# A change to a kernel

A Trainium2 kernel in raw Bass. Each change is traced through the code before it is run; then its result is given, and at the end why.

## The inputs

From the reference program:

~~~python
kernel_name = 'mk_xattn_ffn_d1_seqx_r8_38d9ca'
~~~

The reference program's inputs, by name, type and shape:

~~~text
x: float32 [8, 256, 256]
ctx_2048: float32 [8, 1601, 256]
L0_xattn_W_fc: float32 [256, 256]
L0_xattn_b_fc: float32 [256]
L0_xattn_W_q: float32 [256, 256]
L0_xattn_b_q: float32 [256]
L0_xattn_W_k: float32 [256, 256]
L0_xattn_b_k: float32 [256]
L0_xattn_W_v: float32 [256, 256, 1, 1]
L0_xattn_b_v: float32 [256]
L0_ffn_gate_w: float32 [256, 8]
L0_ffn_base_gate_up: float32 [256, 1024]
L0_ffn_base_down: float32 [512, 256]
L0_ffn_expert_gate_up: float32 [8, 256, 1024]
L0_ffn_expert_down: float32 [8, 512, 256]
~~~

## The kernel

This version passes the check below.

~~~python
from contextlib import ExitStack
import concourse.bass as bass
from concourse import mybir
F32 = mybir.dt.float32
F32R = mybir.dt.float32r
ALU = mybir.AluOpType
ACT = mybir.ActivationFunctionType
AX = mybir.AxisListType
P = 128
B = 8
NQ = 256
NK = 1601
D = 256
KC = D // P
H = 16
DH = D // H
PAIRS = H // 2
EPS = 1e-5
QT = NQ // P
KT = -(-NK // P)
VS = DH + 1
VW = H * VS + 32 - VS
CHUNKS = [(0, NQ)] + [(o, 256) for o in range(0, NK - 65, 256)] + [(NK - 66, 66)]
NCH = len(CHUNKS)
RANGES = [(0, 402), (402, 400), (802, 400), (NK - 400, 400)]
HQ = H * QT
GROUPS = 4
STEPS = GROUPS * KT
def side_order():
    chunk = [("turn", 0), ("fc", 0), ("resid", 0), ("fc", 1), ("proj", 0)]
    for c in range(2, NCH):
        chunk += [("fc", c), ("proj", c - 1), ("val", c - 1)]
    chunk += [("proj", NCH - 1), ("val", NCH - 1)]
    score = [("score", n) for n in range(len(RANGES) * HQ)]
    need = [next(c for c in range(1, NCH) if min(CHUNKS[c][0] + CHUNKS[c][1], NK) >= o + w) for o, w in RANGES]
    steps = [[] for _ in range(STEPS)]
    done, nc_, ns_ = {}, 0, 0
    for s in range(STEPS - 3):
        while nc_ < len(chunk) and nc_ <= s * 0.9:
            steps[s].append(chunk[nc_])
            done[chunk[nc_]] = s
            nc_ += 1
        left = STEPS - 4 - s
        quota = -(-(len(score) - ns_) // max(left, 1)) if s >= 10 else 0
        quota = min(quota, 4)
        for _ in range(quota):
            if ns_ < len(score) and s >= done.get(("proj", need[ns_ // HQ]), STEPS) + 3:
                steps[s].append(score[ns_])
                ns_ += 1
    assert nc_ == len(chunk) and ns_ == len(score), (nc_, ns_)
    steps[STEPS - 2].append(("turnmax", 0))
    return steps
SIDE = side_order()
UNITS = [u for step in SIDE for u in step]
NU = len(UNITS)
UNIT_AT = {u: n for n, u in enumerate(UNITS)}
assert NU % 2 == 0
FIRST_UNIT = [sum(len(x) for x in SIDE[:s]) for s in range(STEPS + 1)]
STACK_DMAS = {c: 24 if c == 0 else 12 for c in range(NCH)}
STACK_SUM = [16 * sum(STACK_DMAS[i] for i in range(c)) for c in range(NCH + 1)]
def key_tile(kt):
    k0 = kt * P
    c = min(1 + k0 // 256, NCH - 1)
    return c, k0 - CHUNKS[c][0], min(P, NK - k0)
def setup(nc, t, x, weights, w_q, b_v):
    with ExitStack() as tmp:
        wraw = tmp.enter_context(nc.sbuf_tensor("wraw", [P, 3, KC, D], F32))
        xall = tmp.enter_context(nc.sbuf_tensor("xall", [P, B * QT, D], F32))
        stats = tmp.enter_context(nc.sbuf_tensor("stats", [P, B * QT, 6], F32))
        mv = tmp.enter_context(nc.sbuf_tensor("mv", [P, B * QT, 2], F32))
        half = tmp.enter_context(nc.sbuf_tensor("half", [P, B * QT], F32))
        vare = tmp.enter_context(nc.sbuf_tensor("vare", [P, B * QT], F32))
        w_in = [tmp.enter_context(nc.semaphore(f"w_in{i}")) for i in range(3)]
        x_all_in = tmp.enter_context(nc.semaphore("x_all_in"))
        small_in = tmp.enter_context(nc.semaphore("small_in"))
        w_hi_done = tmp.enter_context(nc.semaphore("w_hi_done"))
        w_lo_done = tmp.enter_context(nc.semaphore("w_lo_done"))
        stats_done = tmp.enter_context(nc.semaphore("stats_done"))
        var_done = tmp.enter_context(nc.semaphore("var_done"))
        rstd_done = tmp.enter_context(nc.semaphore("rstd_done"))
        set_done = tmp.enter_context(nc.semaphore("set_done"))
        ones_done = tmp.enter_context(nc.semaphore("ones_done"))
        with nc.Block() as block:
            @block.sync
            def _(sp):
                sp.dma_start(xall[:, :, :], x.rearrange("b (t p) d -> p (b t) d", p=P)).then_inc(x_all_in, 16)
                for i, w in enumerate(weights):
                    sp.dma_start(wraw[:, i, :, :], w.rearrange("(c p) n -> p c n", p=P)).then_inc(w_in[i], 16)
                for i, bias in enumerate(t.bias_in):
                    sp.dma_start(t.bias[:, i, :], bias.rearrange("(c p) -> p c", p=P),
                                 allow_slow_non_contiguous=True).then_inc(small_in, 16)
                sp.dma_start(t.bv[:, :], b_v.partition_broadcast(P)).then_inc(small_in, 16)
                sp.dma_start(t.wq[:, :, :], w_q.rearrange("(c p) n -> p c n", p=P)).then_inc(small_in, 16)
                sp.wait_ge(small_in, 16 * (len(t.bias_in) + 2))
            @block.gpsimd
            def _(pool):
                pool.memset(t.ident[:, :], 0.0).then_inc(set_done, 1)
                pool.memset(half[:, :], -0.5).then_inc(set_done, 1)
                pool.wait_ge(set_done, 1)
                pool.affine_select(out=t.ident[:, :], in_=t.ident[:, :], compare_op=ALU.not_equal, fill=1.0,
                                   base=0, pattern=[[-1, P]], channel_multiplier=1).then_inc(set_done, 1)
                for par in range(2):
                    pool.wait_ge(set_done, 3 + 3 * par)
                    pool.memset(t.qst[par][:, :, :].bitcast(F32), 0.0).then_inc(set_done, 1)
                    pool.wait_ge(set_done, 4 + 3 * par)
                    pool.memset(t.kst[par][96:97, :, :].bitcast(F32), 1.0).then_inc(set_done, 1)
                    pool.wait_ge(set_done, 5 + 3 * par)
                    pool.memset(t.v[par][:, :, :], 1.0).then_inc(set_done, 1)
                pool.wait_ge(var_done, 1)
                pool.wait_ge(set_done, 2)
                pool.tensor_tensor(t.rstd[:, :], vare[:, :], half[:, :], ALU.pow).then_inc(rstd_done, 1)
                pool.wait_ge(rstd_done, 1)
                pool.wait_ge(set_done, 9)
            @block.vector
            def _(dve):
                dve.wait_ge(x_all_in, 16)
                for i in range(B * QT):
                    dve.bn_stats(stats[:, i, :], xall[:, i, :]).then_inc(stats_done, 1)
                dve.wait_ge(stats_done, B * QT)
                for i in range(B * QT):
                    dve.bn_aggr(mv[:, i, :], stats[:, i, :]).then_inc(stats_done, 1)
                dve.wait_ge(stats_done, 2 * B * QT)
                dve.tensor_scalar(vare[:, :], mv[:, :, 1], EPS, None, ALU.add).then_inc(var_done, 1)
                dve.tensor_copy(t.mean[:, :], mv[:, :, 0]).then_inc(var_done, 1)
                for i in range(3):
                    dve.wait_ge(w_hi_done, i + 1)
                    dve.tensor_tensor(t.wlo[:, i, :, :], wraw[:, i, :, :], t.whi[:, i, :, :].bitcast(F32),
                                      ALU.subtract).then_inc(w_lo_done, 1)
                dve.wait_ge(w_lo_done, 3)
                dve.wait_ge(var_done, 2)
            @block.scalar
            def _(act):
                for i in range(3):
                    act.wait_ge(w_in[i], 16)
                    act.activation(t.whi[:, i, :, :], wraw[:, i, :, :], ACT.Copy).then_inc(w_hi_done, 1)
def attention(nc, t, x, ctx_t, x1):
    with ExitStack() as ctx:
        def sb(name, shape, dt):
            return ctx.enter_context(nc.sbuf_tensor(name, shape, dt))
        def sem(name):
            return ctx.enter_context(nc.semaphore(name))
        raw = sb("raw", [P, KC, 256], F32)
        chi = sb("chi", [P, KC, 256], F32R)
        clo = sb("clo", [P, KC, 256], F32R)
        fc = sb("fc", [P, KC, 256], F32)
        fhi = sb("fhi", [P, KC, 256], F32R)
        flo = sb("flo", [P, KC, 256], F32R)
        phi = sb("phi", [P, KC, 256], F32R)
        plo = sb("plo", [P, KC, 256], F32R)
        xn = fc
        res = [sb(f"res{i}", [P, QT, D], F32) for i in range(2)]
        prob = [sb(f"prob{i}", [P, 4 * NQ], F32) for i in range(2)]
        accsb = sb("accsb", [P, NQ], F32)
        att = accsb[:, 0:P].rearrange("p (q j d) -> p q j d", q=QT, d=DH)
        rec = sb("rec", [P, QT, 4], F32)
        mx = sb("mx", [P, HQ, len(RANGES)], F32)
        mxr = sb("mxr", [P, HQ], F32)
        mrow = sb("mrow", [HQ, P], F32R)
        st = [ctx.enter_context(nc.psum_tensor(f"st{i}", [P, 4 * NQ], F32)) for i in range(2)]
        acc = [ctx.enter_context(nc.psum_tensor(f"acc{i}", [P, 512], F32)) for i in range(2)]
        side = [ctx.enter_context(nc.psum_tensor(f"side{i}", [P, 512], F32)) for i in range(2)]
        side_full = sem("side_full")
        side_free = [sem("side_free0"), sem("side_free1")]
        raw_in = sem("raw_in")
        x_in = sem("x_in")
        xn_done = sem("xn_done")
        xb_done = sem("xb_done")
        hi_c = sem("hi_c")
        lo_c = sem("lo_c")
        hi_f = sem("hi_f")
        lo_f = sem("lo_f")
        phi_done = sem("phi_done")
        stack_in = sem("stack_in")
        row_in = sem("row_in")
        mx_done = sem("mx_done")
        st_full = sem("st_full")
        exp_done = sem("exp_done")
        pv_done = sem("pv_done")
        acc_out = sem("acc_out")
        ot_full = sem("ot_full")
        rec_done = sem("rec_done")
        norm_done = sem("norm_done")
        x1_ready = sem("x1_ready")
        x1_out = sem("x1_out")
        def after(eng, s, value, first):
            if not first:
                eng.wait_ge(s, value)
        def unit_full(eng, b, n):
            eng.wait_ge(side_full, b * NU + n + 1)
        def unit_out(eng, b, n):
            eng.wait_ge(side_free[n % 2], b * (NU // 2) + n // 2 + 1)
        def pe_unit(pe, b, par, n, first):
            kind, c = UNITS[n]
            bank = side[n % 2]
            after(pe, side_free[n % 2], b * (NU // 2) + n // 2, first and n < 2)
            if kind == "turn":
                pe.wait_ge(xn_done, QT * b + QT)
                for k in range(KC):
                    for q in range(QT):
                        mm = pe.transpose(bank[:, (k * QT + q) * P:(k * QT + q + 1) * P],
                                          xn[:, q, k * P:(k + 1) * P], t.ident[:, :])
            elif kind == "resid":
                unit_out(pe, b, UNIT_AT["fc", 0])
                for q in range(QT):
                    for k in range(KC):
                        mm = pe.transpose(bank[:, q * D + k * P:q * D + (k + 1) * P],
                                          fc[:, k, q * P:(q + 1) * P], t.ident[:, :])
            elif kind == "proj" and c == 0:
                for m in range(KC):
                    for k in range(KC):
                        mm = pe.matmul(bank[:, m * 256:m * 256 + NQ], t.wq[:, k, m * P:(m + 1) * P], fc[:, k, :],
                                       start=(k == 0), stop=(k == KC - 1))
            elif kind in ("fc", "proj"):
                w = CHUNKS[c][1]
                if kind == "fc":
                    pe.wait_ge(lo_c, NCH * b + c + 1)
                    wi, hi, lo = 0, chi, clo
                else:
                    pe.wait_ge(lo_f, (NCH - 1) * b + c)
                    wi, hi, lo = 1, fhi, flo
                for m in range(KC):
                    i = 0
                    for k in range(KC):
                        for wt, mov in ((t.whi, hi), (t.whi, lo), (t.wlo, hi)):
                            mm = pe.matmul(bank[:, m * 256:m * 256 + w], wt[:, wi, k, m * P:(m + 1) * P],
                                           mov[:, k, 0:w], start=(i == 0), stop=(i == 3 * KC - 1))
                            i += 1
            elif kind == "val":
                pe.wait_ge(lo_f, (NCH - 1) * b + c)
                tiles = [kt for kt in range(KT) if key_tile(kt)[0] == c]
                for j, kt in enumerate(tiles):
                    _, o, rows = key_tile(kt)
                    i = 0
                    for k in range(KC):
                        for a, wt in ((fhi, t.whi), (fhi, t.wlo), (flo, t.whi)):
                            mm = pe.matmul(bank[0:rows, j * D:(j + 1) * D], a[:, k, o:o + rows],
                                           wt[:, 2, k, :], start=(i == 0), stop=(i == 3 * KC - 1))
                            i += 1
            elif kind == "score":
                r, hq = divmod(c, HQ)
                if hq == 0:
                    o, w = RANGES[r]
                    last = next(i for i in range(1, NCH) if min(CHUNKS[i][0] + CHUNKS[i][1], NK) >= o + w)
                    pe.wait_ge(stack_in, b * STACK_SUM[NCH] + STACK_SUM[last + 1])
                o, w = RANGES[r]
                mm = pe.matmul(bank[:, 0:w], t.qst[par][0:96, hq // 4, (hq % 4) * P:(hq % 4 + 1) * P],
                               t.kst[par][0:96, hq // 4, o:o + w], start=True, stop=True)
            else:
                pe.wait_ge(mx_done, b + 1)
                mm = pe.transpose(bank[0:HQ, 0:P], mxr[:, :], t.ident[:, :])
            mm.then_inc(side_full, 1)
        def act_chunk_high(act, c):
            w = CHUNKS[c][1]
            act.activation(chi[:, :, 0:w], raw[:, :, 0:w], ACT.Copy).then_inc(hi_c, 1)
        def act_fc_high(act, b, c):
            w = CHUNKS[c][1]
            unit_out(act, b, UNIT_AT["fc", c])
            act.activation(fhi[:, :, 0:w], fc[:, :, 0:w], ACT.Copy).then_inc(hi_f, 1)
        def act_unit(act, b, par, n, first):
            kind, c = UNITS[n]
            bank = side[n % 2]
            if kind in ("resid", "score"):
                return
            unit_full(act, b, n)
            if kind == "turn":
                after(act, lo_c, NCH * b, first)
                act.activation(raw[:, :, :], bank[:, :].rearrange("p (k q) -> p k q", k=KC),
                               ACT.Copy).then_inc(side_free[n % 2], 1)
                unit_out(act, b, n)
                act_chunk_high(act, 0)
            elif kind == "fc":
                w = CHUNKS[c][1]
                if c == 1:
                    unit_full(act, b, UNIT_AT["proj", 0])
                else:
                    after(act, lo_f, (NCH - 1) * b + max(c - 1, 0), first and c == 0)
                for m in range(KC):
                    op = act.activation(fc[:, m, 0:w], bank[:, m * 256:m * 256 + w], ACT.Relu,
                                        bias=t.bias[:, 0, m:m + 1])
                op.then_inc(side_free[n % 2], 1)
                if c + 1 < NCH:
                    act.wait_ge(raw_in, 16 * ((NCH - 1) * b + c + 1))
                    act_chunk_high(act, c + 1)
                if c == 1:
                    act_fc_high(act, b, 1)
            elif kind == "proj":
                w = CHUNKS[c][1]
                after(act, stack_in, b * STACK_SUM[NCH] + STACK_SUM[c], first and c == 0)
                for m in range(KC):
                    op = act.activation(phi[:, m, 0:w], bank[:, m * 256:m * 256 + w], ACT.Identity,
                                        bias=t.bias[:, 1 if c == 0 else 2, m:m + 1])
                op.then_inc(phi_done, 1)
            elif kind == "val":
                tiles = [kt for kt in range(KT) if key_tile(kt)[0] == c]
                rows = key_tile(tiles[0])[2]
                k = len(tiles)
                dst = t.v[par][0:rows, tiles[0]:tiles[0] + k, 0:H * VS].rearrange("p k (h s) -> p k h s", s=VS)
                act.activation(dst[:, :, :, 0:DH],
                               bank[0:rows, 0:k * D].rearrange("p (k h s) -> p k h s", k=k, s=DH),
                               ACT.Copy).then_inc(side_free[n % 2], 1)
                if c + 1 < NCH:
                    act_fc_high(act, b, c + 1)
            else:
                after(act, row_in, 16 * b, first)
                act.activation(mrow[:, :], bank[0:HQ, 0:P], ACT.Copy, scale=-1.0).then_inc(side_free[n % 2], 1)
        def dve_unit(dve, b, par, n):
            kind, c = UNITS[n]
            bank = side[n % 2]
            if kind == "resid":
                unit_full(dve, b, n)
                dve.wait_ge(xb_done, b + 1)
                dve.tensor_tensor(res[par][:, :, :], bank[:, :].rearrange("p (q d) -> p q d", q=QT),
                                  res[par][:, :, :], ALU.add).then_inc(side_free[n % 2], 1)
            elif kind == "proj":
                w = CHUNKS[c][1]
                dve.wait_ge(phi_done, NCH * b + c + 1)
                for m in range(KC):
                    op = dve.scalar_tensor_tensor(plo[:, m, 0:w], in0=bank[:, m * 256:m * 256 + w],
                                                  scalar=t.bias[:, 1 if c == 0 else 2, m:m + 1],
                                                  in1=phi[:, m, 0:w].bitcast(F32), op0=ALU.add, op1=ALU.subtract)
                op.then_inc(side_free[n % 2], 1)
            elif kind == "score":
                r, hq = divmod(c, HQ)
                unit_full(dve, b, n)
                dve.tensor_reduce(mx[:, hq, r:r + 1], bank[:, 0:RANGES[r][1]], AX.X, ALU.max)\
                   .then_inc(side_free[n % 2], 1)
                if c == len(RANGES) * HQ - 1:
                    unit_out(dve, b, n)
                    unit_out(dve, b, n - 1)
                    dve.tensor_reduce(mxr[:, :], mx[:, :, :], AX.X, ALU.max).then_inc(mx_done, 1)
        def dve_normalise_input(dve, b, par):
            dve.wait_ge(x_in, 16 * (b + 1))
            for q in range(QT):
                mean, rstd = t.mean[:, bass.ds(QT * b + q, 1)], t.rstd[:, bass.ds(QT * b + q, 1)]
                dve.tensor_scalar(xn[:, q, :], res[par][:, q, :], mean, rstd, ALU.subtract, ALU.mult).then_inc(xn_done, 1)
        def pool_side(pool, b, par, first):
            def low_chunk(c):
                w = CHUNKS[c][1]
                pool.wait_ge(hi_c, NCH * b + c + 1)
                pool.tensor_tensor(clo[:, :, 0:w], raw[:, :, 0:w], chi[:, :, 0:w].bitcast(F32),
                                   ALU.subtract).then_inc(lo_c, 1)
            def low_fc(c):
                w = CHUNKS[c][1]
                pool.wait_ge(hi_f, (NCH - 1) * b + c)
                pool.tensor_tensor(flo[:, :, 0:w], fc[:, :, 0:w], fhi[:, :, 0:w].bitcast(F32),
                                   ALU.subtract).then_inc(lo_f, 1)
            pool.wait_ge(xn_done, QT * (b + 1))
            for q in range(QT):
                op = pool.tensor_tensor(res[par][:, q, :], res[par][:, q, :], t.bv[:, :], ALU.add)
            op.then_inc(xb_done, 1)
            low_chunk(0)
            for c in range(NCH):
                if c + 1 < NCH:
                    low_chunk(c + 1)
                if c > 0:
                    low_fc(c)
        def sp_load_x(sp, b, par, first):
            after(sp, x1_out, 16 * (b - 1), first)
            sp.dma_start(res[par][:, :, :], x[b].rearrange("(t p) d -> p t d", p=P)).then_inc(x_in, 16)
        def sp_side(sp, b, par):
            for c in range(1, NCH):
                o, w = CHUNKS[c]
                sp.wait_ge(lo_c, NCH * b + c)
                sp.dma_start(raw[:, :, 0:w], ctx_t[b].rearrange("(k p) n -> p k n", p=P)[:, :, o:o + w])\
                  .then_inc(raw_in, 16)
                if c >= 2:
                    sp_stack(sp, b, par, c - 2)
            sp_stack(sp, b, par, NCH - 2)
            sp_stack(sp, b, par, NCH - 1)
            unit_out(sp, b, UNIT_AT["turnmax", 0])
            sp.dma_start(t.qst[par][96:97, :, :].rearrange("p a n -> p (a n)").bitcast(F32),
                         mrow[:, :].bitcast(F32)).then_inc(row_in, 16)
        def sp_stack(sp, b, par, c):
            unit_out(sp, b, UNIT_AT["proj", c])
            for g in range(3):
                for p in range(4):
                    if c == 0:
                        part = (phi, phi, plo)[g]
                        for j in range(2):
                            dst = t.qst[par][32 * g + 16 * j:32 * g + 16 * j + 16, p::4, j * NQ:(j + 1) * NQ]
                            src = part[32 * p + 16 * j:32 * p + 16 * j + 16, :, 0:NQ]
                            sp.dma_start(dst.bitcast(F32), src.bitcast(F32)).then_inc(stack_in, 16)
                    else:
                        o, w = CHUNKS[c]
                        lead = max(CHUNKS[c - 1][0] + CHUNKS[c - 1][1] - o, 0) if c > 1 else 0
                        part = (phi, plo, phi)[g]
                        dst = t.kst[par][32 * g:32 * g + 32, p::4, o + lead:o + w]
                        src = part[32 * p:32 * p + 32, :, lead:w]
                        sp.dma_start(dst.bitcast(F32), src.bitcast(F32)).then_inc(stack_in, 16)
        def pe_scores(pe, b, par, s, first):
            g, kt = divmod(s, KT)
            rows = key_tile(kt)[2]
            if s == 0:
                pe.wait_ge(row_in, 16 * (b + 1))
            after(pe, exp_done, STEPS * b + s - 1, first and s < 2)
            for i in range(2):
                mm = pe.matmul(st[s % 2][0:rows, i * 2 * NQ:(i + 1) * 2 * NQ],
                               t.kst[par][0:97, 2 * g + i, kt * P:kt * P + rows],
                               t.qst[par][0:97, 2 * g + i, :], start=True, stop=True)
            mm.then_inc(st_full, 1)
        def pe_values(pe, b, par, s, first):
            g, kt = divmod(s, KT)
            rows = key_tile(kt)[2]
            pe.wait_ge(exp_done, STEPS * b + s + 1)
            if kt == 0:
                after(pe, norm_done, GROUPS * b + g - 1, first and g < 2)
            for j in range(4):
                h = 4 * g + j
                mm = pe.matmul(acc[g % 2][32 * j:32 * j + 32, 0:NQ], t.v[par][0:rows, kt, VS * h:VS * h + 32],
                               prob[s % 2][0:rows, j * NQ:(j + 1) * NQ], start=(kt == 0), stop=(kt == KT - 1))
            mm.then_inc(pv_done, 1)
        def pe_turn_out(pe, b, g):
            pe.wait_ge(acc_out, GROUPS * b + g + 1)
            for q in range(QT):
                mm = pe.transpose(acc[g % 2][:, NQ + q * P:NQ + (q + 1) * P], accsb[:, q * P:(q + 1) * P],
                                  t.ident[:, :])
            mm.then_inc(ot_full, 1)
        def dve_acc_out(dve, b, g, first):
            dve.wait_ge(pv_done, STEPS * b + KT * (g + 1))
            after(dve, ot_full, GROUPS * b + g, first and g == 0)
            after(dve, x1_ready, GROUPS * b + g, first and g == 0)
            dve.tensor_copy(accsb[:, :], acc[g % 2][:, 0:NQ]).then_inc(acc_out, 1)
        def dve_normalise(dve, b, par, g):
            dve.wait_ge(ot_full, GROUPS * b + g + 1)
            o = acc[g % 2][:, NQ:2 * NQ].rearrange("p (q j s) -> p q j s", q=QT, s=32)
            dve.reciprocal(rec[:, :, :], o[:, :, :, DH]).then_inc(rec_done, 1)
            dve.wait_ge(rec_done, GROUPS * b + g + 1)
            dve.tensor_tensor(att, o[:, :, :, 0:DH],
                              rec[:, :, :].unsqueeze(3).broadcast_to([P, QT, 4, DH]),
                              ALU.mult).then_inc(norm_done, 1)
            dve.wait_ge(norm_done, GROUPS * b + g + 1)
            r = res[par][:, :, g * 4 * DH:(g + 1) * 4 * DH]
            dve.tensor_tensor(r, r, att.rearrange("p q j s -> p q (j s)"), ALU.add)\
               .then_inc(x1_ready, 1)
        def sp_store(sp, b, par):
            sp.wait_ge(x1_ready, GROUPS * (b + 1))
            sp.dma_start(x1[b].rearrange("(t p) d -> p t d", p=P), res[par][:, :, :]).then_inc(x1_out, 16)
        def batches(eng, body):
            body(0, 0, True, False)
            with eng.Fori(0, B // 2 - 1) as i:
                body(2 * i + 1, 1, False, False)
                body(2 * i + 2, 0, False, False)
            body(B - 1, 1, False, True)
        with nc.Block() as block:
            @block.sync
            def _(sp):
                def body(b, par, first, last):
                    if not last:
                        sp_load_x(sp, b + 1, 1 - par, first)
                        sp_side(sp, b + 1, 1 - par)
                    sp_store(sp, b, par)
                sp_load_x(sp, 0, 0, True)
                sp_side(sp, 0, 0)
                batches(sp, body)
                sp.wait_ge(x1_out, 16 * B)
            @block.gpsimd
            def _(pool):
                pool_side(pool, 0, 0, True)
                with pool.Fori(0, B // 2 - 1) as i:
                    pool_side(pool, 2 * i + 1, 1, False)
                    pool_side(pool, 2 * i + 2, 0, False)
                pool_side(pool, B - 1, 1, False)
            @block.scalar
            def _(act):
                def body(b, par, first, last):
                    for s in range(STEPS):
                        rows = key_tile(s % KT)[2]
                        act.wait_ge(st_full, STEPS * b + s + 1)
                        if not (first and s < 2):
                            act.wait_ge(pv_done, STEPS * b + s - 1)
                        act.activation(prob[s % 2][0:rows, :], st[s % 2][0:rows, :], ACT.Exp,
                                       scale=float(DH) ** -0.5).then_inc(exp_done, 1)
                        if not last:
                            for n in range(FIRST_UNIT[s], FIRST_UNIT[s + 1]):
                                act_unit(act, b + 1, 1 - par, n, False)
                for n in range(NU):
                    act_unit(act, 0, 0, n, True)
                batches(act, body)
            @block.vector
            def _(dve):
                def body(b, par, first, last):
                    if not last:
                        dve_normalise_input(dve, b + 1, 1 - par)
                    for s in range(STEPS):
                        g, kt = divmod(s, KT)
                        if kt == 1 and g > 0:
                            dve_acc_out(dve, b, g - 1, first)
                        if kt == 3 and g > 0:
                            dve_normalise(dve, b, par, g - 1)
                        if not last:
                            for n in range(FIRST_UNIT[s], FIRST_UNIT[s + 1]):
                                dve_unit(dve, b + 1, 1 - par, n)
                    dve_acc_out(dve, b, GROUPS - 1, first)
                    dve_normalise(dve, b, par, GROUPS - 1)
                dve_normalise_input(dve, 0, 0)
                for n in range(NU):
                    dve_unit(dve, 0, 0, n)
                batches(dve, body)
            @block.tensor
            def _(pe):
                def body(b, par, first, last):
                    for s in range(STEPS):
                        g, kt = divmod(s, KT)
                        pe_scores(pe, b, par, s, first)
                        lo, hi = FIRST_UNIT[s], FIRST_UNIT[s + 1]
                        mid = (lo + hi) // 2
                        if not last:
                            for n in range(lo, mid):
                                pe_unit(pe, b + 1, 1 - par, n, False)
                        if s > 0:
                            pe_values(pe, b, par, s - 1, first)
                        if kt == 2 and g > 0:
                            pe_turn_out(pe, b, g - 1)
                        if not last:
                            for n in range(mid, hi):
                                pe_unit(pe, b + 1, 1 - par, n, False)
                    pe_values(pe, b, par, STEPS - 1, first)
                    pe_turn_out(pe, b, GROUPS - 1)
                for n in range(NU):
                    pe_unit(pe, 0, 0, n, True)
                batches(pe, body)
I = 512
E = 8
FT = I // P
T = B * NQ // P
TW = 512
TC = B * NQ // TW
def ffn(nc, ident, x1, gate_w, gate_up, down, out):
    with ExitStack() as ctx:
        def sb(name, shape, dt):
            return ctx.enter_context(nc.sbuf_tensor(name, shape, dt))
        def sem(name):
            return ctx.enter_context(nc.semaphore(name))
        y = sb("y", [P, T, D], F32)
        stats = sb("stats2", [P, T, 6], F32)
        mv = sb("mv2", [P, T, 2], F32)
        vare = sb("vare2", [P, T], F32)
        half = sb("half2", [P, T], F32)
        rstd = sb("rstd2", [P, T], F32)
        xn = sb("xn2", [P, 2, D], F32)
        xnt = sb("xnt", [P, KC, T * P], F32)
        gw = sb("gw", [P, KC, E], F32)
        lt = sb("lt", [E, T * P], F32)
        top = sb("top", [P, T], F32)
        ex = sb("ex", [P, T, E], F32)
        pr = sb("pr", [P, T, E], F32)
        beats = sb("beats", [P, T, E, E], F32)
        rank = sb("rank", [P, T, E], F32)
        comb = sb("comb", [P, T, E + 1], F32)
        wgu = [sb(f"wgu{i}", [P, KC, 2 * I], F32) for i in range(2)]
        wdn = [sb(f"wdn{i}", [P, FT, D], F32) for i in range(2)]
        sil = [sb(f"sil{i}", [P, TW], F32) for i in range(2)]
        h = [sb(f"h{i}", [P, FT, TW], F32) for i in range(2)]
        pg = [ctx.enter_context(nc.psum_tensor(f"pg{i}", [P, TW], F32)) for i in range(2)]
        pu = [ctx.enter_context(nc.psum_tensor(f"pu{i}", [P, TW], F32)) for i in range(2)]
        py = [ctx.enter_context(nc.psum_tensor(f"py{i}", [P, D], F32)) for i in range(4)]
        y_in = sem("y_in")
        gw_in = sem("gw_in")
        w_in = [sem("ew_in0"), sem("ew_in1")]
        out_done = sem("out_done")
        st_done = sem("st_done")
        v_done = sem("v_done")
        half_done = sem("half_done")
        r_done = sem("r_done")
        n_done = sem("n_done")
        turned = sem("turned")
        xnt_done = sem("xnt_done")
        logit_full = sem("logit_full")
        lt_done = sem("lt_done")
        lt_turned = sem("lt_turned")
        chain = sem("chain")
        sub_done = sem("sub_done")
        exp_done = sem("gate_exp_done")
        comb_done = sem("comb_done")
        g_full = sem("g_full")
        sil_done = sem("sil_done")
        h_done = sem("h_done")
        y_full = sem("y_full")
        y_done = sem("y_done")
        def after(eng, s, value, first):
            if not first:
                eng.wait_ge(s, value)
        def experts(eng, body):
            body(0, 0, True)
            body(1, 1, False)
            with eng.Fori(1, E // 2) as i:
                body(2 * i, 0, False)
                body(2 * i + 1, 1, False)
            body(E, 0, False)
        with nc.Block() as block:
            @block.sync
            def _(sp):
                sp.dma_start(y[:, :, :], x1.rearrange("b (t p) d -> p (b t) d", p=P)).then_inc(y_in, 16)
                sp.dma_start(gw[:, :, :], gate_w.rearrange("(k p) e -> p k e", p=P)).then_inc(gw_in, 16)
                def load(e, par, first):
                    after(sp, y_full, T * (e - 1), first)
                    sp.dma_start(wgu[par][:, :, :], gate_up[e].rearrange("(k p) n -> p k n", p=P))\
                      .then_inc(w_in[par], 16)
                    sp.dma_start(wdn[par][:, :, :], down[e].rearrange("(k p) n -> p k n", p=P))\
                      .then_inc(w_in[par], 16)
                load(0, 0, True)
                load(1, 1, True)
                with sp.Fori(1, E // 2) as i:
                    load(2 * i, 0, False)
                    load(2 * i + 1, 1, False)
                load(E, 0, False)
                sp.wait_ge(y_done, (E + 1) * T)
                sp.dma_start(out.rearrange("b (t p) d -> p (b t) d", p=P), y[:, :, :]).then_inc(out_done, 16)
                sp.wait_ge(out_done, 16)
            @block.gpsimd
            def _(pool):
                pool.memset(half[:, :], -0.5).then_inc(half_done, 1)
                pool.memset(comb[:, :, E:E + 1], 1.0).then_inc(half_done, 1)
                pool.wait_ge(half_done, 1)
                pool.wait_ge(v_done, 1)
                pool.tensor_tensor(rstd[:, :], vare[:, :], half[:, :], ALU.pow).then_inc(r_done, 1)
            @block.vector
            def _(dve):
                links = [0]
                def link(op):
                    links[0] += 1
                    op.then_inc(chain, 1)
                    dve.wait_ge(chain, links[0])
                dve.wait_ge(y_in, 16)
                for i in range(T):
                    dve.bn_stats(stats[:, i, :], y[:, i, :]).then_inc(st_done, 1)
                dve.wait_ge(st_done, T)
                for i in range(T):
                    dve.bn_aggr(mv[:, i, :], stats[:, i, :]).then_inc(st_done, 1)
                dve.wait_ge(st_done, 2 * T)
                dve.tensor_scalar(vare[:, :], mv[:, :, 1], EPS, None, ALU.add).then_inc(v_done, 1)
                dve.wait_ge(r_done, 1)
                for i in range(T):
                    if i >= 2:
                        dve.wait_ge(turned, i - 1)
                    dve.tensor_scalar(xn[:, i % 2, :], y[:, i, :], mv[:, i, 0:1], rstd[:, i:i + 1],
                                      ALU.subtract, ALU.mult).then_inc(n_done, 1)
                dve.wait_ge(lt_turned, 1)
                logits = pg[0][:, 0:T * E].rearrange("p (t e) -> p t e", e=E)
                link(dve.tensor_reduce(top[:, :], logits, AX.X, ALU.max))
                dve.tensor_tensor(ex[:, :, :], logits, top[:, :].unsqueeze(2).broadcast_to([P, T, E]),
                                  ALU.subtract).then_inc(sub_done, 1)
                dve.wait_ge(exp_done, 1)
                link(dve.tensor_reduce(top[:, :], ex[:, :, :], AX.X, ALU.add))
                link(dve.reciprocal(top[:, :], top[:, :]))
                link(dve.tensor_tensor(pr[:, :, :], ex[:, :, :], top[:, :].unsqueeze(2).broadcast_to([P, T, E]),
                                       ALU.mult))
                for e in range(E):
                    if e > 0:
                        dve.tensor_tensor(beats[:, :, e, 0:e], pr[:, :, e:e + 1].broadcast_to([P, T, e]),
                                          pr[:, :, 0:e], ALU.is_gt)
                    op = dve.tensor_tensor(beats[:, :, e, e:E], pr[:, :, e:e + 1].broadcast_to([P, T, E - e]),
                                           pr[:, :, e:E], ALU.is_ge)
                link(op)
                link(dve.tensor_reduce(rank[:, :, :], beats[:, :, :, :].rearrange("p t a b -> p t b a"), AX.X,
                                       ALU.add))
                link(dve.scalar_tensor_tensor(comb[:, :, 0:E], in0=rank[:, :, :], scalar=2.5, in1=pr[:, :, :],
                                              op0=ALU.is_lt, op1=ALU.mult))
                link(dve.tensor_reduce(top[:, :], comb[:, :, 0:E], AX.X, ALU.add))
                link(dve.reciprocal(top[:, :], top[:, :]))
                link(dve.tensor_tensor(comb[:, :, 0:E], comb[:, :, 0:E],
                                       top[:, :].unsqueeze(2).broadcast_to([P, T, E]), ALU.mult))
                dve.wait_ge(half_done, 2)
                def body(e, par, first):
                    for c in range(TC):
                        n = TC * e + c
                        for f in range(FT):
                            dve.wait_ge(sil_done, FT * n + f + 1)
                            if f == 0:
                                after(dve, y_full, 4 * (n - 1), first and c < 2)
                            dve.tensor_tensor(h[c % 2][:, f, :], sil[f % 2][:, :], pu[f % 2][:, :],
                                              ALU.mult).then_inc(h_done, 1)
                        for q in range(4):
                            t = 4 * c + q
                            dve.wait_ge(y_full, 4 * n + q + 1)
                            w = comb[:, t, :][:, bass.ds(e, 1)]
                            dve.scalar_tensor_tensor(y[:, t, :], in0=py[q][:, :], scalar=w, in1=y[:, t, :],
                                                     op0=ALU.mult, op1=ALU.add).then_inc(y_done, 1)
                experts(dve, body)
            @block.scalar
            def _(act):
                for i in range(T):
                    act.wait_ge(turned, i + 1)
                    act.activation(xnt[:, :, i * P:(i + 1) * P],
                                   py[i % 4][:, :].rearrange("p (k q) -> p k q", k=KC), ACT.Copy)\
                       .then_inc(xnt_done, 1)
                for c in range(TC):
                    act.wait_ge(logit_full, c + 1)
                    act.activation(lt[:, c * TW:(c + 1) * TW], pu[c % 2][0:E, :], ACT.Copy).then_inc(lt_done, 1)
                act.wait_ge(sub_done, 1)
                act.activation(ex[:, :, :], ex[:, :, :], ACT.Exp).then_inc(exp_done, 1)
                def body(e, par, first):
                    for c in range(TC):
                        n = TC * e + c
                        for f in range(FT):
                            act.wait_ge(g_full, FT * n + f + 1)
                            after(act, h_done, FT * n + f - 1, first and c == 0 and f < 2)
                            act.activation(sil[f % 2][:, :], pg[f % 2][:, :], ACT.Silu).then_inc(sil_done, 1)
                experts(act, body)
            @block.tensor
            def _(pe):
                for i in range(T):
                    pe.wait_ge(n_done, i + 1)
                    if i >= 4:
                        pe.wait_ge(xnt_done, i - 3)
                    for k in range(KC):
                        mm = pe.transpose(py[i % 4][:, k * P:(k + 1) * P], xn[:, i % 2, k * P:(k + 1) * P],
                                          ident[:, :])
                    mm.then_inc(turned, 1)
                pe.wait_ge(gw_in, 16)
                pe.wait_ge(xnt_done, T)
                for c in range(TC):
                    if c >= 2:
                        pe.wait_ge(lt_done, c - 1)
                    for k in range(KC):
                        mm = pe.matmul(pu[c % 2][0:E, :], gw[:, k, :], xnt[:, k, c * TW:(c + 1) * TW],
                                       start=(k == 0), stop=(k == KC - 1))
                    mm.then_inc(logit_full, 1)
                pe.wait_ge(lt_done, TC)
                for i in range(T):
                    mm = pe.transpose(pg[0][:, i * E:(i + 1) * E], lt[:, i * P:(i + 1) * P], ident[0:E, 0:E])
                mm.then_inc(lt_turned, 1)
                pe.wait_ge(sub_done, 1)
                def body(e, par, first):
                    pe.wait_ge(w_in[par], 16 * (e + 2 - par))
                    for c in range(TC):
                        n = TC * e + c
                        for f in range(FT):
                            after(pe, h_done, FT * n + f - 1, first and c == 0 and f < 2)
                            for dst, o in ((pg[f % 2], f * P), (pu[f % 2], I + f * P)):
                                for k in range(KC):
                                    mm = pe.matmul(dst[:, :], wgu[par][:, k, o:o + P],
                                                   xnt[:, k, c * TW:(c + 1) * TW], start=(k == 0),
                                                   stop=(k == KC - 1))
                            mm.then_inc(g_full, 1)
                        pe.wait_ge(h_done, FT * (n + 1))
                        for q in range(4):
                            after(pe, y_done, 4 * (n - 1) + q + 1, first and c == 0)
                            for f in range(FT):
                                mm = pe.matmul(py[q][:, :], h[c % 2][:, f, q * P:(q + 1) * P], wdn[par][:, f, :],
                                               start=(f == 0), stop=(f == FT - 1))
                            mm.then_inc(y_full, 1)
                experts(pe, body)
class Kept:
    pass
def attend(nc, x, ctx_t, w_fc, b_fc, w_q, b_q, w_k, b_k, w_v, b_v, x1, ident):
    with ExitStack() as ctx:
        def sb(name, shape, dt):
            return ctx.enter_context(nc.sbuf_tensor(name, shape, dt))
        t = Kept()
        t.kst = [sb(f"kst{i}", [P, PAIRS, NK], F32R) for i in range(2)]
        t.qst = [sb(f"qst{i}", [P, PAIRS, 2 * NQ], F32R) for i in range(2)]
        t.v = [sb(f"v{i}", [P, KT, VW], F32) for i in range(2)]
        t.whi = sb("whi", [P, 3, KC, D], F32R)
        t.wlo = sb("wlo", [P, 3, KC, D], F32R)
        t.wq = sb("wq", [P, KC, D], F32)
        t.bias = sb("bias", [P, 3, KC], F32)
        t.bias_in = [b_fc, b_q, b_k]
        t.bv = sb("bv", [P, D], F32)
        t.ident = ident
        t.mean = sb("mean", [P, B * QT], F32)
        t.rstd = sb("rstd", [P, B * QT], F32)
        setup(nc, t, x, [w_fc, w_k, w_v], w_q, b_v)
        attention(nc, t, x, ctx_t, x1)
def program(nc, x, ctx_t, w_fc, b_fc, w_q, b_q, w_k, b_k, w_v, b_v, gate_w, gate_up, down, out):
    x1 = nc.dram_tensor("x1", [B, NQ, D], F32).ap()
    with nc.sbuf_tensor("ident", [P, P], F32) as ident:
        attend(nc, x, ctx_t, w_fc, b_fc, w_q, b_q, w_k, b_k, w_v, b_v, x1, ident)
        ffn(nc, ident, x1, gate_w, gate_up, down, out)
def kernel(**inputs):
    import numpy as np
    import concourse.bacc as bacc
    from concourse.bass_utils import run_bass_kernel_spmd
    a = {n: np.asarray(v) for n, v in inputs.items()}
    arrays = {
        "x": a["x"],
        "ctx_t": np.ascontiguousarray(a["ctx_2048"].transpose(0, 2, 1)),
        "w_fc": np.ascontiguousarray(a["L0_xattn_W_fc"].T), "b_fc": a["L0_xattn_b_fc"],
        "w_q": np.ascontiguousarray(a["L0_xattn_W_q"].T), "b_q": a["L0_xattn_b_q"],
        "w_k": np.ascontiguousarray(a["L0_xattn_W_k"].T), "b_k": a["L0_xattn_b_k"],
        "w_v": np.ascontiguousarray(a["L0_xattn_W_v"].reshape(D, D).T), "b_v": a["L0_xattn_b_v"],
        "gate_w": a["L0_ffn_gate_w"],
        "gate_up": np.concatenate([a["L0_ffn_expert_gate_up"], a["L0_ffn_base_gate_up"][None]]),
        "down": np.concatenate([a["L0_ffn_expert_down"], a["L0_ffn_base_down"][None]]),
    }
    nc = bacc.Bacc("TRN2", target_bir_lowering=False, num_devices=1)
    ins = [nc.dram_tensor(n, v.shape, mybir.dt.from_np(v.dtype), kind="ExternalInput").ap()
           for n, v in arrays.items()]
    out = nc.dram_tensor("out", (B, NQ, D), F32, kind="ExternalOutput").ap()
    program(nc, *ins, out)
    r = run_bass_kernel_spmd(nc, [arrays], core_ids=[0])
    return r.results[0]["out"]
~~~

## The check

Each version is built for the chip and then run in the instruction-level simulator with its race detector on. The run must end, and the outputs must be finite and agree with the reference within bounds. A version can fail by a data race, a semaphore race, a deadlock, NaN or inf, wrong values, a read of memory that it has not written, or a refusal by the build. The simulator fills memory that was never written with NaN and refuses most reads of bytes that still belong to an earlier tile.

## Change 1, to the kernel above

~~~diff
--- before.py
+++ after.py
@@ -26,8 +26,9 @@
 HQ = H * QT
 GROUPS = 4
 STEPS = GROUPS * KT
+CHUNK_RATE = 0.75
 def side_order():
-    chunk = [("turn", 0), ("fc", 0), ("resid", 0), ("fc", 1), ("proj", 0)]
+    chunk = [("turn", 0), ("fc", 0), ("resid", 0), ("proj", 0), ("fc", 1)]
     for c in range(2, NCH):
         chunk += [("fc", c), ("proj", c - 1), ("val", c - 1)]
     chunk += [("proj", NCH - 1), ("val", NCH - 1)]
@@ -36,13 +37,13 @@
     steps = [[] for _ in range(STEPS)]
     done, nc_, ns_ = {}, 0, 0
     for s in range(STEPS - 3):
-        while nc_ < len(chunk) and nc_ <= s * 0.9:
+        while nc_ < len(chunk) and nc_ <= s * CHUNK_RATE:
             steps[s].append(chunk[nc_])
             done[chunk[nc_]] = s
             nc_ += 1
         left = STEPS - 4 - s
         quota = -(-(len(score) - ns_) // max(left, 1)) if s >= 10 else 0
-        quota = min(quota, 4)
+        quota = min(quota, 5)
         for _ in range(quota):
             if ns_ < len(score) and s >= done.get(("proj", need[ns_ // HQ]), STEPS) + 3:
                 steps[s].append(score[ns_])
@@ -249,6 +250,11 @@
                 pe.wait_ge(mx_done, b + 1)
                 mm = pe.transpose(bank[0:HQ, 0:P], mxr[:, :], t.ident[:, :])
             mm.then_inc(side_full, 1)
+        def act_load(act, b, c):
+            o, w = CHUNKS[c]
+            act.wait_ge(lo_c, NCH * b + c)
+            act.dma_start(raw[:, :, 0:w], ctx_t[b].rearrange("(k p) n -> p k n", p=P)[:, :, o:o + w])\
+               .then_inc(raw_in, 16)
         def act_chunk_high(act, c):
             w = CHUNKS[c][1]
             act.activation(chi[:, :, 0:w], raw[:, :, 0:w], ACT.Copy).then_inc(hi_c, 1)
@@ -268,6 +274,7 @@
                                ACT.Copy).then_inc(side_free[n % 2], 1)
                 unit_out(act, b, n)
                 act_chunk_high(act, 0)
+                act_load(act, b, 1)
             elif kind == "fc":
                 w = CHUNKS[c][1]
                 if c == 1:
@@ -283,6 +290,8 @@
                     act_chunk_high(act, c + 1)
                 if c == 1:
                     act_fc_high(act, b, 1)
+                if c < 2:
+                    act_load(act, b, c + 2)
             elif kind == "proj":
                 w = CHUNKS[c][1]
                 after(act, stack_in, b * STACK_SUM[NCH] + STACK_SUM[c], first and c == 0)
@@ -290,6 +299,8 @@
                     op = act.activation(phi[:, m, 0:w], bank[:, m * 256:m * 256 + w], ACT.Identity,
                                         bias=t.bias[:, 1 if c == 0 else 2, m:m + 1])
                 op.then_inc(phi_done, 1)
+                if 0 < c < NCH - 3:
+                    act_load(act, b, c + 3)
             elif kind == "val":
                 tiles = [kt for kt in range(KT) if key_tile(kt)[0] == c]
                 rows = key_tile(tiles[0])[2]
@@ -358,15 +369,8 @@
             after(sp, x1_out, 16 * (b - 1), first)
             sp.dma_start(res[par][:, :, :], x[b].rearrange("(t p) d -> p t d", p=P)).then_inc(x_in, 16)
         def sp_side(sp, b, par):
-            for c in range(1, NCH):
-                o, w = CHUNKS[c]
-                sp.wait_ge(lo_c, NCH * b + c)
-                sp.dma_start(raw[:, :, 0:w], ctx_t[b].rearrange("(k p) n -> p k n", p=P)[:, :, o:o + w])\
-                  .then_inc(raw_in, 16)
-                if c >= 2:
-                    sp_stack(sp, b, par, c - 2)
-            sp_stack(sp, b, par, NCH - 2)
-            sp_stack(sp, b, par, NCH - 1)
+            for c in range(NCH):
+                sp_stack(sp, b, par, c)
             unit_out(sp, b, UNIT_AT["turnmax", 0])
             sp.dma_start(t.qst[par][96:97, :, :].rearrange("p a n -> p (a n)").bitcast(F32),
                          mrow[:, :].bitcast(F32)).then_inc(row_in, 16)
~~~

### Trace

1. Hunks, in order.
 - `CHUNK_RATE = 0.75` is new. `chunk` swaps `("fc", 1)` and `("proj", 0)`, which alters unit numbers and hence the `side[n % 2]` banks.
 - The placement rate falls from 0.9 to 0.75, and the quota cap rises from 4 to 5.
 - `act_load` is new: the scalar queue waits on `lo_c`, DMAs `ctx_t` into `raw` and increments `raw_in`.
 - Calls: `turn` loads chunk 1, `fc` with c<2 loads c+2, and `proj` with 0<c<NCH-3 loads c+3.
 - `sp_side` loses its loads and `lo_c` waits, keeping only `sp_stack(0..NCH-1)` and the row DMA.

2. Constants. `range(0, 1536, 256)` gives six offsets, so CHUNKS is (0,256), six of 256 keys and (1535,66). NCH=8, KT=13, STEPS=52, HQ=32. There are 5+18+2=25 chunk units and 128 scores. With turnmax, NU=154, which is even, so the parity arithmetic stands.

3. Does the slower schedule still satisfy `assert nc_ == len(chunk) and ns_ == len(score)`? Chunk index n lands at step ceil(n/0.75), so index 24 lands at 32. `need` is 2, 4, 5, 7. Those projections have indices 9, 15, 18, 23 and steps 12, 20, 24, 31, so score ranges open at 15, 23, 27, 34.
 Quota at s=15: ceil(128/33)=4. It stays 4 through s=22, giving ns=32. At 23, ceil(96/25)=4, and range 1 is open. ns=64 after 30, and range 2 is open at 31. ns=96 after 38, and range 3 is open at 39. Steps 39 to 43 place 20, leaving 12, and steps 44 to 47 place 3 each. All 128 are placed before s=49. Turnmax at step 50 is after the last score.

4. New unit order: turn 0, fc0 1, resid 2, proj0 3, fc1 4, fc2 5, proj1 6, val1 7, fc3 8. Is `fc` still correct for resid and proj0? Resid waits `unit_out(pe, b, UNIT_AT["fc", 0])`, and proj0 follows it on the PE queue, so both see relu'd chunk 0. The next writer is act's fc1, after `unit_full(act, b, n)` with n=4. Since `side_full` counts units and the Trainium skill states that matmuls complete in program order, resid and proj0 have finished reading. The extra wait on proj0 (n=3) is now redundant but satisfiable.

5. Banks after the swap. proj0 uses bank 1, waiting `side_free[1] >= 77b+1` (fc0). fc1 uses bank 0, waiting `side_free[0] >= 77b+2` (turn by act, resid by vector). fc2 uses bank 1 and waits 77b+2, with proj0 freed by vector after `phi_done`. Each increment of a parity is separated from the next by PE's own wait, so no threshold can be met by a different unit's increment.

6. Act's proj0 now precedes fc1. It waits `stack_in` for all of the previous batch, writes `phi`, and increments `phi_done` to 8b+1. Stack DMAs go out after the vector pass writes `plo` and frees n=3. `proj` 1 waits STACK_SUM[1]=384 more, so `phi` is not overwritten under the stack. No wait here depends on fc1. This closes.

7. Do the loads cover every chunk once, in order? turn:1; fc0:2; fc1:3; proj1..proj4: 4,5,6,7. Seven loads, and `raw_in` reaches 16*(7b+7). The first wait, in fc0, is 16*(7b+1), satisfied by turn's load. fc1 wants load 2, issued in fc0; fc2 wants load 3, issued in fc1; fc3 wants load 4, issued in proj1, which comes before fc3. fc6 wants load 7, from proj4, which follows fc5 and precedes fc6. fc7 waits for none. Order and counts match.

8. Can `act.wait_ge(lo_c, NCH * b + c)` block act on something act must issue later? Pool runs low_chunk 0, 1, 2, low_fc 1, low_chunk 3, low_fc 2, and so on.
 - Load 1 wants low_chunk(0), whose `hi_c` came from `act_chunk_high(act, 0)` just before.
 - Load 2 wants low_chunk(1); high 1 was issued in fc0 before the load.
 - Load 3 wants low_chunk(2), fed by high 2 earlier in fc1.
 - Load 4 in proj1 wants low_chunk(3): pool must first finish low_fc(1), whose `hi_f` was given in fc1, and high 3 was given in fc2.
 - Load 7 in proj4 wants low_chunk(6): needs low_fc(4), with `hi_f` given by val3, and high 6 given by fc5. Both precede proj4.
 Pool waits only on `xn_done`, `hi_c` and `hi_f`, so none of these waits is circular.

9. Is `raw` free at each load? Pool's low_chunk(c-1) waits `hi_c`, so `lo_c` at 8b+c implies both the scalar read and the pool read have finished. That act wait precedes the DMA issue. For c=1 the preceding writer is turn's activation, finished under `unit_out` before `act_chunk_high(act, 0)`. At the next batch, turn waits `lo_c` 8b. Engine and DMA on one queue need the semaphore rather than program order, and it is present.

10. Two DMAs on `raw_in` could mix increments, a hazard the Trainium skill's DMA page warns about. Load c+1 waits `lo_c` 8b+c+1, which requires high c, which waited for all 16 increments of load c. Only one is in flight.

11. Removing the SP loads removes SP's `lo_c` waits. What did they protect besides `raw`? `sp_stack` has its own `unit_out` on proj c, covering phi and plo. Destinations `kst[par]`/`qst[par]` were last read by PE two batches back in queue order, before proj c. Stack c+1 cannot mix with stack c, because act's proj c+1 waits STACK_SUM[c+1]. `res` loads remain after the row DMA and store. Closed.

12. Does the swap or lag deadlock PE against act in a step? Act's exp(s) needs scores(s), issued first in PE step s, and values s-2, issued in step s-1. Units in PE's first half wait only on units of this step or earlier, which act and vector reach after exp(s) and after pv of s-2. Vector's turn-out wait at kt=3 concerns PE step s-1. A score waiting on stack `last` has proj `last` at least three steps behind it, and SP serves stacks in the same order with nothing else between.

13. Legality: the scalar queue may issue plain DMAs by hardware descriptors (the Trainium skill's DMA page). Source and destination are both F32 and unchanged, with no cast. `b` in the loop is an expression already used in act's waits, and `ctx_t[b]` was formed the same way on SP. Descriptors are about 256 runs, far below 65,535.

14. `xn` aliases `fc`: does the next normalisation overlap low_fc(7)? val7 on PE waits `lo_f`, scores follow it at steps 33 and later, and vector waits for those. Closed.

15. No fault survives. The riskiest new access is act's DMA into the single `raw`, closed by `act.wait_ge(lo_c, NCH * b + c)`. The chief remaining doubt is a builder limit on dynamic DMAs in act's loop, which nothing printed suggests. The forecast is a pass.

Verdict before the run: it passes the check (chance of passing: 90 in 100).

### Result

The version passed the check.

## Why change 1 passed

A near version deadlocked:

~~~text
DeadlockException: Deadlock detected!
simulate(): machine quiescent with 53 timeline(s) still parked — deadlock:
  core 0 I-187: parked on SemWait { wait: SyncWait { sync_type: semaphore, id: 113, ant_name: Some("side_free0"), wait_mode: sem_ge_imm, wait_value: Some(4), wait_reg: None }, receive_overhead_ns: 0 }
  core 0 I-2638: parked on SemWait { wait: SyncWait { sync_type: semaphore, id: 123, ant_name: Some("phi_done"), wait_mode: sem_ge_imm, wait_value: Some(2), wait_reg: None }, receive_overhead_ns: 7 }
[cut]
~~~

From that version to this one:

~~~diff
--- before.py
+++ after.py
@@ -291,6 +291,6 @@
                 if c == 1:
                     act_fc_high(act, b, 1)
-                if c == 0:
-                    act_load(act, b, 2)
+                if c < 2:
+                    act_load(act, b, c + 2)
             elif kind == "proj":
                 w = CHUNKS[c][1]
@@ -300,5 +300,5 @@
                                         bias=t.bias[:, 1 if c == 0 else 2, m:m + 1])
                 op.then_inc(phi_done, 1)
-                if c + 3 < NCH:
+                if 0 < c < NCH - 3:
                     act_load(act, b, c + 3)
             elif kind == "val":
~~~

The scalar queue now both issues each load of `raw` and makes the `hi_c` increment that the load's guard needs. In `act_load`, `act.wait_ge(lo_c, NCH * b + c)` requires `low_chunk(c - 1)` on gpsimd, hence `act_chunk_high(act, c - 1)` earlier on the scalar queue. The rule comes from the code: a wait cannot be met by an instruction queued behind it.

After the swap, `proj` 0 precedes `fc` 1, and high 2 is issued in `fc` 1. The passing version issues load 3 after that, through `if c < 2:`, and `if 0 < c < NCH - 3:` keeps it out of `proj` 0.

The near version's `if c + 3 < NCH:` put load 3 in `proj` 0. There it waits for `lo_c` 3, so gpsimd must see `hi_c` 3, which `fc` 1 behind it supplies. Scalar never reaches `fc` 1, nor `proj` 1.

The message fits: vector is likely I-2638, wanting `phi_done` 2 from `proj` 1. I-187 is likely `sp_stack` for `proj` 1, unit 6, wanting `side_free0` 4. The scalar `lo_c` entry is not among the printed lines.

On a chip. No chip run of this version is shown, and a pass in the simulator leaves that open.

The trace in hindsight. The forecast was right. Step 8 decided it: it tested each kind of load against the scalar work already issued, and placed load 3 after high 2 in `fc` 1, exactly where the near version differed. Step 7 confirmed seven loads, chunks 1 to 7, each once and in order. Recounting the 154 units, the score placement through step 47, and 384 for the first stack gives the same values. No step rested on left-out lines; the builder limit mentioned in step 15 was a guess, and the pass settles that doubt for this build.

To carry over. When loads move onto the engine that also feeds their buffer-free semaphore, and units are reordered, check for each load that the increment its wait needs does not depend on work queued behind it on that engine.
